# A change to a kernel

A Trainium2 kernel in Tile. Each change is traced through the code before it is run; then its result is given, and at the end why.

## The reference

~~~python
import numpy as np
import jax
import jax.numpy as jnp
def _softmax(x, axis=-1):
    return jax.nn.softmax(x, axis=axis)
def _gelu(x):
    return jax.nn.gelu(x, approximate=True)
def _silu(x):
    return jax.nn.silu(x)
def _sigmoid(x):
    return jax.nn.sigmoid(x)
def _layernorm(x, axis=-1, eps=1e-05):
    m = jnp.mean(x, axis=axis, keepdims=True)
    v = jnp.var(x, axis=axis, keepdims=True)
    return (x - m) / jnp.sqrt(v + eps)
def _scatter_add(tgt, idx, src, axis=0):
    return tgt.at[idx].add(src)
def _segment_sum(src, seg, n):
    return jax.ops.segment_sum(src, seg, n)
kernel_name = 'mk_adaln_ffn_d1_seqx_r4_c4f3bc'
def setup_inputs(seed: int=0):
    np.random.seed(seed)
    _w = jnp.asarray
    def _rec_inputs():
        import jax
        import jax.numpy as jnp
        _rk = jax.random.key(seed)
        x = -1.394e-06 + 0.9999 * jax.random.normal(jax.random.fold_in(_rk, 1), (8, 256, 512), jnp.float32)
        _lenS = 256 - jax.random.randint(jax.random.fold_in(_rk, 7), (8,), 0, max(1, 256 // 4) + 1, jnp.int32)
        _lenS2 = 256 - jax.random.randint(jax.random.fold_in(_rk, 8), (8,), 0, max(1, 256 // 4) + 1, jnp.int32)
        cond_2048 = -0.00499425 + 1.0058 * jax.random.normal(jax.random.fold_in(_rk, 11), (8, 512), jnp.float32)
        return (x, cond_2048)
    x, cond_2048 = _rec_inputs()
    def _L0_cond_setup():
        import jax, jax.numpy as jnp
        import numpy as np
        B, T, D = (16, 128, 512)
        key = jax.random.key(seed)
        k0, k1, k2, k3 = jax.random.split(key, 4)
        scale = 1.0 / np.sqrt(D)
        return {'initial_state': jax.random.normal(k0, (B, D), jnp.float32), 'inputs': jax.random.normal(k1, (B, T, D), jnp.float32), 'W_ih': jax.random.normal(k2, (D, 3 * D), jnp.float32) * scale, 'W_hh': jax.random.normal(k3, (D, 3 * D), jnp.float32) * scale, 'b_ih': jnp.zeros((3 * D,), jnp.float32), 'b_hh': jnp.zeros((3 * D,), jnp.float32)}
    _L0_cond_all = _L0_cond_setup()
    _L0_cond_in = {k: v for k, v in _L0_cond_all.items() if k in ('W_ih', 'W_hh', 'b_ih', 'b_hh')}
    del _L0_cond_all
    def _L0_ffn_setup():
        import jax, jax.numpy as jnp
        import numpy as np
        H = 512
        E = 8
        TOPK = 2
        I_MOE = 256
        I_SH = 1024
        def _silu_and_mul(gu):
            g, u = jnp.split(gu, 2, axis=-1)
            return jax.nn.silu(g) * u
        key = jax.random.key(seed)
        ks = jax.random.split(key, 6)
        s = lambda *sh: 1.0 / np.sqrt(sh[-2])
        hidden_states = jax.random.normal(ks[0], (2, 256, H), dtype=jnp.float32)
        w_gate = jax.random.normal(ks[1], (H, E), dtype=jnp.float32) * (1.0 / np.sqrt(H))
        w_gate_up = jax.random.normal(ks[2], (E, H, 2 * I_MOE), dtype=jnp.float32) * (1.0 / np.sqrt(H))
        w_down = jax.random.normal(ks[3], (E, I_MOE, H), dtype=jnp.float32) * (1.0 / np.sqrt(I_MOE))
        w_sh_gate_up = jax.random.normal(ks[4], (H, 2 * I_SH), dtype=jnp.float32) * (1.0 / np.sqrt(H))
        w_sh_down = jax.random.normal(ks[5], (I_SH, H), dtype=jnp.float32) * (1.0 / np.sqrt(I_SH))
        return {'hidden_states': hidden_states, 'w_gate': w_gate, 'w_gate_up': w_gate_up, 'w_down': w_down, 'w_sh_gate_up': w_sh_gate_up, 'w_sh_down': w_sh_down}
    _L0_ffn_all = _L0_ffn_setup()
    _L0_ffn_in = {k: v for k, v in _L0_ffn_all.items() if k in ('w_gate', 'w_gate_up', 'w_down', 'w_sh_gate_up', 'w_sh_down')}
    del _L0_ffn_all
    return {'x': x, 'cond_2048': cond_2048, 'L0_cond_W_ih': _L0_cond_in['W_ih'], 'L0_cond_W_hh': _L0_cond_in['W_hh'], 'L0_cond_b_ih': _L0_cond_in['b_ih'], 'L0_cond_b_hh': _L0_cond_in['b_hh'], 'L0_ffn_w_gate': _L0_ffn_in['w_gate'], 'L0_ffn_w_gate_up': _L0_ffn_in['w_gate_up'], 'L0_ffn_w_down': _L0_ffn_in['w_down'], 'L0_ffn_w_sh_gate_up': _L0_ffn_in['w_sh_gate_up'], 'L0_ffn_w_sh_down': _L0_ffn_in['w_sh_down']}
def reference(x, cond_2048, L0_cond_W_ih, L0_cond_W_hh, L0_cond_b_ih, L0_cond_b_hh, L0_ffn_w_gate, L0_ffn_w_gate_up, L0_ffn_w_down, L0_ffn_w_sh_gate_up, L0_ffn_w_sh_down):
    import jax
    import jax.numpy as jnp
    def _L0_cond_ref(initial_state, inputs, W_ih, W_hh, b_ih, b_hh):
        import jax, jax.numpy as jnp
        import numpy as np
        B, T, D = (16, 128, 512)
        def cell(h, x):
            gi = x @ W_ih + b_ih
            gh = h @ W_hh + b_hh
            i_r, i_z, i_n = jnp.split(gi, 3, axis=-1)
            h_r, h_z, h_n = jnp.split(gh, 3, axis=-1)
            r = jax.nn.sigmoid(i_r + h_r)
            z = jax.nn.sigmoid(i_z + h_z)
            n = jnp.tanh(i_n + r * h_n)
            h_new = (1.0 - z) * n + z * h
            return (h_new, h_new)
        xs = jnp.swapaxes(inputs, 0, 1)
        _, hs = jax.lax.scan(cell, initial_state, xs)
        return jnp.swapaxes(hs, 0, 1)
    def _L0_ffn_ref(hidden_states, w_gate, w_gate_up, w_down, w_sh_gate_up, w_sh_down):
        import jax, jax.numpy as jnp
        import numpy as np
        H = 512
        E = 8
        TOPK = 2
        I_MOE = 256
        I_SH = 1024
        def _silu_and_mul(gu):
            g, u = jnp.split(gu, 2, axis=-1)
            return jax.nn.silu(g) * u
        orig_shape = hidden_states.shape
        x = hidden_states.reshape(-1, orig_shape[-1])
        router_logits = x @ w_gate
        probs = jax.nn.softmax(router_logits, axis=-1)
        topk_w, topk_ids = jax.lax.top_k(probs, TOPK)
        topk_w = topk_w / jnp.sum(topk_w, axis=-1, keepdims=True)
        combine = jnp.sum(topk_w[..., None] * jax.nn.one_hot(topk_ids, E, dtype=x.dtype), axis=1)
        gu = jnp.einsum('th,ehf->etf', x, w_gate_up)
        act = _silu_and_mul(gu)
        eo = jnp.einsum('eti,eih->eth', act, w_down)
        routed = jnp.einsum('te,eth->th', combine, eo)
        shared = _silu_and_mul(x @ w_sh_gate_up) @ w_sh_down
        return (routed + shared).reshape(orig_shape)
    x = x + _L0_ffn_ref(_L0_cond_ref(cond_2048, x, L0_cond_W_ih, L0_cond_W_hh, L0_cond_b_ih, L0_cond_b_hh), L0_ffn_w_gate, L0_ffn_w_gate_up, L0_ffn_w_down, L0_ffn_w_sh_gate_up, L0_ffn_w_sh_down)
    return x
_drawn_inputs = setup_inputs
def setup_inputs(seed=0):
    import zlib
    import numpy as np
    out = dict(_drawn_inputs(seed))
    spreads = {'L0_cond_b_ih': (0.0, 0.1), 'L0_cond_b_hh': (0.0, 0.339)}
    factors = {}
    for name, (base, spread) in spreads.items():
        noise = np.random.default_rng([zlib.crc32(name.encode()), seed]).standard_normal(out[name].shape)
        drawn = base * np.exp(spread * noise) if base else spread * noise
        out[name] = jnp.asarray(drawn.astype(out[name].dtype))
    for name, factor in factors.items():
        out[name] = (out[name] * factor).astype(out[name].dtype)
    return out
~~~

## The kernel

This version passes the check below. Lines that stand in the diff are not repeated here, as marked.

~~~python
# ... lines 1 to 10 stand in the diff
PSUM = bass.MemoryType.PSUM
P = 128
# ... lines 13 to 18 stand in the diff
    tc: tile.TileContext,
    x: bass.AP,
    h0: bass.AP,
    w_ih: bass.AP,
    w_hh: bass.AP,
    b_ih: bass.AP,
    b_hh: bass.AP,
    w_gate: bass.AP,
    w_gate_up: bass.AP,
    w_down: bass.AP,
    w_sh_gate_up: bass.AP,
    w_sh_down: bass.AP,
    out: bass.AP,
):
    nc = tc.nc
    B, T, D = x.shape
    G3 = w_ih.shape[1]
    E = w_gate.shape[1]
    IM = w_down.shape[1]
    ISH = w_sh_down.shape[0]
# ... lines 39 to 84 stand in the diff
    h0v = h0.rearrange("b (q j i) -> b j q i", q=NQ, j=4)
    for j in range(4):
# ... lines 87 to 121 stand in the diff
        for q in range(NQ):
            nc.tensor.transpose(ps[:, q, :], x_tiles[k][:, q * P : (q + 1) * P], ident)
        xT = two.tile([P, NQ, P], F32, tag="xT", name=f"xT_{k}", bufs=1)
# ... lines 125 to 147 stand in the diff
    def open_gates(n):
        c, t = divmod(n, SC)
# ... lines 150 to 166 stand in the diff
                nc.tensor.matmul(
                    ps[32 * j : 32 * (j + 1), 0 : 3 * P].rearrange("p (a i) -> p a i", i=32),
                    hT[:, q, :],
                    whh_v[:, q, :, j, :],
                    start=False,
                    stop=(q == NQ - 1),
                    skip_group_check=True,
                )
        hf = h.rearrange("p q i -> p (q i)")
        rz = state.tile([P, 2 * P], F32, tag="rz", name=f"rz_{n}")
        nc.scalar.activation(rz, ps[:, 0 : 2 * P], AF.Sigmoid)
        nt = state.tile([P, P], F32, tag="nt", name=f"nt_{n}")
        nc.vector.tensor_tensor(nt, ps[:, 2 * P : 3 * P], rz[:, 0:P], ALU.mult)
        nc.vector.tensor_tensor(nt, seeds[c % NS][:, ts, 3 * P : 4 * P], nt, ALU.add)
        nn = state.tile([P, P], F32, tag="nn", name=f"nn_{n}")
        nc.scalar.activation(nn, nt, AF.Tanh)
        if n + 1 < T:
            open_gates(n + 1)
        omz = state.tile([P, P], F32, tag="omz", name=f"omz_{n}")
        nc.vector.tensor_scalar(omz, rz[:, P : 2 * P], -1.0, 1.0, ALU.mult, ALU.add)
        zh = state.tile([P, P], F32, tag="zh", name=f"zh_{n}")
        nc.vector.tensor_tensor(zh, rz[:, P : 2 * P], hf, ALU.mult)
        nc.vector.tensor_tensor(nn, omz, nn, ALU.mult)
        nc.vector.tensor_tensor(hf, nn, zh, ALU.add)
        transpose_state(n + 1)
        if t == 0:
            hc_of[k] = two.tile([P, NQ, P], F32, tag="hc", name=f"hc_{k}")
        nc.gpsimd.tensor_copy(
# ... lines 195 to 202 stand in the diff
            nc.tensor.matmul(ps, hc[:, q, :], wg[:, q, :], start=(q == 0), stop=(q == NQ - 1))
        lg = two.tile([P, E], F32, tag="lg", name=f"lg_{k}")
        nc.scalar.copy(lg, ps)
        of_j = lg.unsqueeze(1).broadcast_to([P, E, E])
        of_e = lg.unsqueeze(2).broadcast_to([P, E, E])
        gt = two.tile([P, E, E], F32, tag="gt", name=f"gt_{k}", bufs=1)
        eq = two.tile([P, E, E], F32, tag="eq", name=f"eq_{k}", bufs=1)
        nc.vector.tensor_tensor(gt, of_j, of_e, ALU.is_gt)
        nc.vector.tensor_tensor(eq, of_j, of_e, ALU.is_equal)
        nc.vector.tensor_tensor(eq, eq, before, ALU.mult)
# ... lines 213 to 323 stand in the diff
]
_OUTS = [((8, 256, 512), "float32")]
def kernel(**inputs):
    import numpy as _np
    import concourse.bacc as _bacc
    import concourse.tile as _tile
    from concourse import mybir as _mybir
    from concourse.bass_utils import run_bass_kernel_spmd as _run
    nc = _bacc.Bacc("TRN2", target_bir_lowering=False, num_devices=1)
    arrays, args = {}, []
    for name in _INS:
        a = _np.ascontiguousarray(inputs[name])
        arrays[f"in_{name}_dram"] = a
        args.append(nc.dram_tensor(f"in_{name}_dram", a.shape, _mybir.dt.from_np(a.dtype), kind="ExternalInput").ap())
    for i, (shape, dtype) in enumerate(_OUTS):
        dt = _mybir.dt.from_np(_np.dtype(dtype))
        args.append(nc.dram_tensor(f"out_{i}_dram", shape, dt, kind="ExternalOutput").ap())
    with _tile.TileContext(nc) as tc:
        kernel_body(tc, *args)
    r = _run(nc, [arrays], core_ids=[0])
    return r.results[0]["out_0_dram"]
~~~

## The check

Each version is built for the chip and then run in the instruction-level simulator with its race detector on. The run must end, and the outputs must be finite and agree with the reference within bounds. A version can fail by a data race, a semaphore race, a deadlock, NaN or inf, wrong values, a read of memory that it has not written, or a refusal by the build. The simulator fills memory that was never written with NaN and refuses most reads of bytes that still belong to an earlier tile. Tile gives a tile its slot at its first write; tiles of one tag take their slots in the order in which the code first writes them, while other ready work may be reordered; a deadlock over slots is found when the kernel is built.

## Change 1, to the kernel above

~~~diff
--- before.py
+++ after.py
@@ -1,10 +1,12 @@
+from collections import deque
 from contextlib import ExitStack
 import concourse.bass as bass
 import concourse.tile as tile
 from concourse import mybir
-from concourse.masks import make_identity
+from concourse.masks import make_identity, make_upper_triangular
 from concourse._compat import with_exitstack
 F32 = mybir.dt.float32
+I32 = mybir.dt.int32
 AF = mybir.ActivationFunctionType
 ALU = mybir.AluOpType
 AX = mybir.AxisListType
@@ -13,6 +15,7 @@
 TS = 16
 SC = 4
 NS = 2
+WINDOWS = (5, 5, 5)
 @with_exitstack
 def kernel_body(
     ctx: ExitStack,
@@ -39,46 +42,48 @@
     NQ = D // P
     NB = T // TS
     NSH = ISH // IM
-    NU = E + NSH
     NF = IM // P
     assert B * TS == P and D == 512 and G3 == 3 * D and IM == 256 and ISH % IM == 0
+    ends = [sum(WINDOWS[: w + 1]) for w in range(len(WINDOWS))]
+    assert ends[-1] < NB
+    WT = max(WINDOWS) * P
+    NT = (2 * WT - E) // P + E
+    NM = WT // P
+    n_tiles = [(2 * w * P - E) // P + E for w in WINDOWS]
+    def window_of(k):
+        return next((w for w, e in enumerate(ends) if k < e), None)
     const = ctx.enter_context(tc.tile_pool(name="const", bufs=1))
     wts = ctx.enter_context(tc.tile_pool(name="wts", bufs=1))
-    stream = ctx.enter_context(tc.tile_pool(name="stream", bufs=2))
-    xpool = ctx.enter_context(tc.tile_pool(name="xpool", bufs=4))
+    up_pool = ctx.enter_context(tc.tile_pool(name="up", bufs=2))
+    down_pool = ctx.enter_context(tc.tile_pool(name="down", bufs=3))
+    xpool = ctx.enter_context(tc.tile_pool(name="xpool", bufs=5))
+    one = ctx.enter_context(tc.tile_pool(name="one", bufs=1))
     state = ctx.enter_context(tc.tile_pool(name="state", bufs=1))
     two = ctx.enter_context(tc.tile_pool(name="two", bufs=2))
     three = ctx.enter_context(tc.tile_pool(name="three", bufs=3))
+    kept = ctx.enter_context(tc.tile_pool(name="kept", bufs=2 * max(WINDOWS) + 2))
     dram = ctx.enter_context(tc.tile_pool(name="dram", bufs=1, space=bass.MemoryType.DRAM))
     ps_gru = ctx.enter_context(tc.tile_pool(name="ps_gru", bufs=1, space=PSUM))
     ps_mm = ctx.enter_context(tc.tile_pool(name="ps_mm", bufs=3, space=PSUM))
     ps_t = ctx.enter_context(tc.tile_pool(name="ps_t", bufs=2, space=PSUM))
     ps_o = ctx.enter_context(tc.tile_pool(name="ps_o", bufs=1, space=PSUM))
+    ctx.enter_context(tc.manual_schedule())
     x_tiles = {}
     def load_x(k):
         xt = xpool.tile([P, D], F32, tag="x", name=f"x_{k}")
         for b in range(B):
             nc.sync.dma_start(xt[b * TS : (b + 1) * TS, :], x[b, k * TS : (k + 1) * TS, :])
         x_tiles[k] = xt
-    def load_w_ih(g, k):
-        t = stream.tile([P, NQ, D], F32, tag="stream", name=f"wih_{k}_{g}")
-        nc.sync.dma_start(t, w_ih[:, g * D : (g + 1) * D].rearrange("(q p) n -> p q n", p=P))
-        return t
-    def load_w_sh(c, k):
-        t = stream.tile([P, NQ, 2, IM], F32, tag="stream", name=f"wsh_{k}_{c}")
-        src = w_sh_gate_up.rearrange("(q p) (two c f) -> p q two c f", p=P, two=2, f=IM)
-        for two_i in range(2):
-            nc.sync.dma_start(t[:, :, two_i, :], src[:, :, two_i, c, :])
-        return t.rearrange("p q two f -> p q (two f)")
     load_x(0)
+    wih = wts.tile([P, NQ, G3], F32, name="wih")
+    for g in range(3):
+        nc.sync.dma_start(
+            wih[:, :, g * D : (g + 1) * D],
+            w_ih[:, g * D : (g + 1) * D].rearrange("(q p) n -> p q n", p=P),
+        )
     bias = const.tile([P, G3], F32, name="bias")
     nc.gpsimd.dma_start(bias, b_ih.partition_broadcast(P))
-    gi = const.tile([P, 4, 4, P], F32, name="gi")
-    gi_dram = [dram.tile([P, 4, 4 * P], F32, name=f"gid_{i}") for i in range(2)]
-    seeds = [const.tile([P, SC, 4 * P], F32, name=f"seeds_{i}") for i in range(NS)]
-    for sd in seeds:
-        nc.gpsimd.memset(sd, 0.0)
-    bias_h = stream.tile([P, G3], F32, tag="stream", name="bias_h")
+    bias_h = up_pool.tile([P, G3], F32, tag="wu", name="bias_h")
     nc.gpsimd.dma_start(bias_h, b_hh.partition_broadcast(P))
     h = state.tile([P, NQ, 32], F32, name="h")
     nc.vector.memset(h, 0.0)
@@ -87,35 +92,70 @@
         nc.gpsimd.dma_start(h[32 * j : 32 * j + B], h0v[:, j])
     whh = wts.tile([P, NQ, G3], F32, name="whh")
     for q in range(NQ):
-        nc.scalar.dma_start(whh[:, q, :], w_hh[q * P : (q + 1) * P, :])
+        nc.sync.dma_start(whh[:, q, :], w_hh[q * P : (q + 1) * P, :])
+    load_x(1)
     wg = wts.tile([P, NQ, E], F32, name="wg")
-    nc.scalar.dma_start(wg, w_gate.rearrange("(q p) e -> p q e", p=P))
-    w_up, w_dn = [], []
-    wshd = w_sh_down.rearrange("(c f p) n -> c p f n", p=P, f=NF)
-    for u in range(NU):
-        t = wts.tile([P, NF, D], F32, name=f"wdn_{u}")
-        if u < E:
-            wu = wts.tile([P, NQ, 2 * IM], F32, name=f"wup_{u}")
-            nc.scalar.dma_start(wu, w_gate_up[u].rearrange("(q p) n -> p q n", p=P))
-            w_up.append(wu)
-            nc.scalar.dma_start(t, w_down[u].rearrange("(f p) n -> p f n", p=P))
-        else:
-            nc.scalar.dma_start(t, wshd[u - E])
-        w_dn.append(t)
+    wsu = [wts.tile([P, NQ, 2, IM], F32, name=f"wsu_{c}") for c in range(NSH)]
+    wsd = [wts.tile([P, NF, D], F32, name=f"wsd_{c}") for c in range(NSH)]
+    def load_shared():
+        nc.sync.dma_start(wg, w_gate.rearrange("(q p) e -> p q e", p=P))
+        up = w_sh_gate_up.rearrange("(q p) (two c f) -> p q two c f", p=P, two=2, f=IM)
+        down = w_sh_down.rearrange("(c f p) n -> c p f n", p=P, f=NF)
+        for c in range(NSH):
+            for two_i in range(2):
+                nc.sync.dma_start(wsu[c][:, :, two_i, :], up[:, :, two_i, c, :])
+            nc.sync.dma_start(wsd[c], down[c])
     ident = const.tile([P, P], F32, name="ident")
     make_identity(nc, ident)
+    tri = const.tile([P, P], F32, name="tri")
+    make_upper_triangular(nc, tri, val=1.0, diag=False)
+    ones = const.tile([P, P], F32, name="ones")
+    nc.gpsimd.memset(ones, 1.0)
     before = const.tile([P, E, E], F32, name="before")
-    nc.vector.memset(before, 0.0)
-    for e in range(1, E):
-        nc.vector.memset(before[:, e, 0:e], 1.0)
-    nc.vector.tensor_tensor(bias[:, 0 : 2 * D], bias[:, 0 : 2 * D], bias_h[:, 0 : 2 * D], ALU.add)
+    upto = const.tile([P, E, E], F32, name="upto")
+    nc.gpsimd.memset(before, 0.0)
+    nc.gpsimd.memset(upto, 0.0)
+    for e in range(E):
+        if e:
+            nc.gpsimd.memset(before[:, e, 0:e], 1.0)
+        nc.gpsimd.memset(upto[:, e, 0 : e + 1], 1.0)
+    def counting(name, step, n, channel=0):
+        i = const.tile([P, n], I32, name=f"{name}_i")
+        nc.gpsimd.iota(i, [[step, n]], base=0, channel_multiplier=channel)
+        f = const.tile([P, n], F32, name=name)
+        nc.vector.tensor_copy(f, i)
+        return f
+    part = counting("part", 0, 1, channel=1)
+    first_row = counting("first_row", WT, E)
+    tile_no = counting("tile_no", 1, NT)
+    tile_row = counting("tile_row", P, NT)
+    full = counting("full", P, NM)
+    seeds = [const.tile([P, SC, 4 * P], F32, name=f"seeds_{i}") for i in range(NS)]
+    for sd in seeds:
+        nc.gpsimd.memset(sd, 0.0)
+    gi = const.tile([P, 4, 4, P], F32, name="gi")
+    gi_dram = [dram.tile([P, 4, 4 * P], F32, name=f"gid_{i}") for i in range(2)]
+    nc.vector.tensor_tensor(
+        bias[:, 0 : 2 * D], bias[:, 0 : 2 * D], bias_h[:, 0 : 2 * D], ALU.add
+    )
     nc.vector.tensor_copy(
         gi[:, :, 2, :].rearrange("p j (q i) -> p j q i", i=32),
         bias_h[:, 2 * D : G3].rearrange("p (q j i) -> p j q i", j=4, i=32),
     )
+    rows = [dram.tile([E * WT + P, D], F32, name=f"rows_{i}") for i in range(2)]
+    none = up_pool.tile([P, NQ * D], F32, tag="wu", name="none")
+    nc.gpsimd.memset(none, 0.0)
+    for r in rows:
+        nc.scalar.dma_start(
+            r[0 : E * WT, :].rearrange("(p n r) d -> p n (r d)", p=P, r=NQ),
+            none.unsqueeze(1).broadcast_to([P, E * WT // (P * NQ), NQ * D]),
+        )
+        nc.scalar.dma_start(r[E * WT :, :], none[:, 0:D])
     banks = [ps_gru.tile([P, 4 * P], F32, name=f"gates_{i}") for i in range(2)]
     for ps in banks:
-        nc.tensor.matmul(ps[:, 0 : 3 * P], seeds[0][:, 0, 0:P], bias[:, 0 : 3 * P], start=True, stop=True)
+        nc.tensor.matmul(
+            ps[:, 0 : 3 * P], seeds[0][:, 0, 0:P], bias[:, 0 : 3 * P], start=True, stop=True
+        )
     xT_of = {}
     def transpose_x(k):
         ps = ps_t.tile([P, NQ, P], F32, tag="tp", name=f"xTp_{k}")
@@ -125,23 +165,37 @@
         nc.scalar.copy(xT, ps)
         xT_of[k] = xT
     def project(k, g):
-        w = load_w_ih(g, k)
-        ps = ps_mm.tile([P, D], F32, tag="mm", name=f"gip_{k}_{g}")
-        for q in range(NQ):
-            nc.tensor.matmul(ps, xT_of[k][:, q, :], w[:, q, :], start=(q == 0), stop=(q == NQ - 1))
-        nc.vector.tensor_tensor(
-            gi[:, :, (0, 1, 3)[g], :].rearrange("p j (q i) -> p j q i", i=32),
-            ps.rearrange("p (q j i) -> p j q i", j=4, i=32),
-            bias[:, g * D : (g + 1) * D].rearrange("p (q j i) -> p j q i", j=4, i=32),
-            ALU.add,
-        )
-        if g == 2:
-            nc.sync.dma_start(
-                gi_dram[k % 2].rearrange("p j n -> p (j n)"),
-                gi.rearrange("p j a n -> p (j a n)"),
+        box = {}
+        def piece(q):
+            if q == 0:
+                box["ps"] = ps_mm.tile([P, D], F32, tag="mm", name=f"gip_{k}_{g}")
+            ps = box["ps"]
+            nc.tensor.matmul(
+                ps,
+                xT_of[k][:, q, :],
+                wih[:, q, g * D : (g + 1) * D],
+                start=(q == 0),
+                stop=(q == NQ - 1),
             )
+            if q < NQ - 1:
+                return
+            nc.vector.tensor_tensor(
+                gi[:, :, (0, 1, 3)[g], :].rearrange("p j (q i) -> p j q i", i=32),
+                ps.rearrange("p (q j i) -> p j q i", j=4, i=32),
+                bias[:, g * D : (g + 1) * D].rearrange("p (q j i) -> p j q i", j=4, i=32),
+                ALU.add,
+            )
+            if g == 2:
+                nc.sync.dma_start(
+                    gi_dram[k % 2].rearrange("p j n -> p (j n)"),
+                    gi.rearrange("p j a n -> p (j a n)"),
+                )
+                projected.add(k)
+        return [(MM, lambda q=q: piece(q)) for q in range(NQ)]
+    projected = set()
     def load_seeds(c):
         k, o = divmod(c * SC, TS)
+        assert k in projected
         src = gi_dram[k % 2].rearrange("(b t) j n -> b j t n", t=TS)
         for j in range(4):
             nc.sync.dma_start(seeds[c % NS][32 * j : 32 * j + B], src[:, j, o : o + SC, :])
@@ -150,17 +204,15 @@
         nc.scalar.copy(banks[n % 2][:, 0 : 3 * P], seeds[c % NS][:, t, 0 : 3 * P])
     hT_of = {}
     def transpose_state(n):
-        hT = two.tile([P, NQ, 32], F32, tag="hT", name=f"hT_{n}")
-        nc.vector.transpose(
-            hT.rearrange("p q b -> p (q b)"), h.rearrange("p q i -> p (q i)")
-        )
+        hT = three.tile([P, NQ, 32], F32, tag="hT", name=f"hT_{n}")
+        nc.vector.transpose(hT.rearrange("p q b -> p (q b)"), h.rearrange("p q i -> p (q i)"))
         hT_of[n] = hT
     whh_v = whh.rearrange("p q (a j i) -> p q a j i", j=4, i=32)
     hc_of = {}
     def step(n):
         k, t = divmod(n, TS)
+        c, ts = divmod(n, SC)
         ps = banks[n % 2]
-        c, ts = divmod(n, SC)
         hT = hT_of.pop(n)
         for q in range(NQ):
             for j in range(4):
@@ -195,8 +247,9 @@
             hc_of[k].rearrange("p q (b t) -> p q b t", t=TS)[:, :, :, t],
             hT_of[n + 1][:, :, 0:B],
         )
-    comb_of = {}
-    def route(k):
+    MM, TR = 0.86, 0.12
+    chosen, weight_of, comb_of, slots_of, count_of, rows_of = {}, {}, {}, {}, {}, {}
+    def choose(k):
         hc = hc_of[k]
         ps = ps_mm.tile([P, E], F32, tag="mm", name=f"lgp_{k}")
         for q in range(NQ):
@@ -213,111 +266,376 @@
         nc.vector.tensor_tensor(gt, gt, eq, ALU.add)
         rank = two.tile([P, E], F32, tag="rank", name=f"rank_{k}")
         nc.vector.tensor_reduce(rank, gt, AX.X, ALU.add)
-        first = two.tile([P, E], F32, tag="first", name=f"first_{k}")
-        second = two.tile([P, E], F32, tag="second", name=f"second_{k}")
-        nc.vector.tensor_scalar(first, rank, 0.0, None, ALU.is_equal)
-        nc.vector.tensor_scalar(second, rank, 1.0, None, ALU.is_equal)
+        ch = two.tile([P, 2, E], F32, tag="ch", name=f"ch_{k}")
+        for i in range(2):
+            nc.vector.tensor_scalar(ch[:, i, :], rank, float(i), None, ALU.is_equal)
+        chosen[k] = ch
         gap8 = two.tile([P, E], F32, tag="gap8", name=f"gap8_{k}")
-        nc.vector.tensor_tensor(gap8, first, second, ALU.subtract)
+        nc.vector.tensor_tensor(gap8, ch[:, 0, :], ch[:, 1, :], ALU.subtract)
         nc.vector.tensor_tensor(gap8, gap8, lg, ALU.mult)
         gap = two.tile([P, 1], F32, tag="gap", name=f"gap_{k}")
         nc.vector.tensor_reduce(gap, gap8, AX.X, ALU.add)
-        w2 = two.tile([P, 2], F32, tag="w2", name=f"w2_{k}")
+        w2 = kept.tile([P, 2], F32, tag="w2", name=f"w2_{k}")
         nc.scalar.activation(w2[:, 0:1], gap, AF.Sigmoid)
         nc.scalar.activation(w2[:, 1:2], gap, AF.Sigmoid, scale=-1.0)
-        comb = two.tile([P, E], F32, tag="comb", name=f"comb_{k}")
-        nc.vector.tensor_scalar(comb, first, w2[:, 0:1], None, ALU.mult)
-        nc.vector.scalar_tensor_tensor(comb, second, w2[:, 1:2], comb, ALU.mult, ALU.add)
+        weight_of[k] = w2
+    def combine_weights(k):
+        ch, w2 = chosen.pop(k), weight_of.pop(k)
+        comb = two.tile([P, E], F32, tag="comb", name=f"comb_{k}", bufs=1)
+        nc.vector.tensor_scalar(comb, ch[:, 0, :], w2[:, 0:1], None, ALU.mult)
+        nc.vector.scalar_tensor_tensor(comb, ch[:, 1, :], w2[:, 1:2], comb, ALU.mult, ALU.add)
         comb_of[k] = comb
+    def give_rows(k):
+        w = window_of(k)
+        ch = chosen.pop(k)
+        any_ = two.tile([P, E], F32, tag="any", name=f"any_{k}")
+        nc.vector.tensor_tensor(any_, ch[:, 0, :], ch[:, 1, :], ALU.add)
+        new = w not in count_of
+        if new:
+            count_of[w] = two.tile([P, E], F32, tag="count", name=f"count_{w}")
+            rows_of[w] = rows[w % 2]
+        ps = ps_mm.tile([P, E], F32, tag="mm", name=f"posp_{k}")
+        nc.tensor.matmul(ps, tri, any_, start=True, stop=new)
+        if not new:
+            nc.tensor.matmul(ps, ones, count_of[w], start=False, stop=True)
+        row = two.tile([P, E], F32, tag="row", name=f"row_{k}")
+        nc.vector.tensor_tensor(row, ps, first_row, ALU.add)
+        nc.vector.tensor_tensor(ch, ch, row.unsqueeze(1).broadcast_to([P, 2, E]), ALU.mult)
+        slf = two.tile([P, 2], F32, tag="slf", name=f"slf_{k}")
+        nc.vector.tensor_reduce(slf, ch, AX.X, ALU.add)
+        sl = kept.tile([P, 2], I32, tag="sl", name=f"sl_{k}")
+        nc.vector.tensor_copy(sl, slf)
+        slots_of[k] = sl
+        if new:
+            nc.vector.tensor_copy(count_of[w], any_)
+        else:
+            nc.vector.tensor_tensor(count_of[w], count_of[w], any_, ALU.add)
+    def send_rows(k):
+        hc = hc_of[k]
+        ps = ps_t.tile([P, D], F32, tag="tp", name=f"hrp_{k}")
+        for q in range(NQ):
+            nc.tensor.transpose(ps[:, q * P : (q + 1) * P], hc[:, q, :], ident)
+        hr = one.tile([P, NQ, P], F32, tag="hr", name=f"hr_{k}")
+        nc.scalar.copy(hr, ps.rearrange("t (p q) -> t q p", q=NQ))
+        for i in range(2):
+            nc.gpsimd.indirect_dma_start(
+                out=rows_of[window_of(k)][:, :],
+                out_offset=bass.IndirectOffsetOnAxis(ap=slots_of[k][:, i : i + 1], axis=0),
+                in_=hr.rearrange("t q p -> t (q p)"),
+                in_offset=None,
+            )
+    index_of = {}
+    def lay_tiles(w):
+        ps = ps_mm.tile([P, E], F32, tag="mm", name=f"cntp_{w}")
+        nc.tensor.matmul(ps, ones, count_of[w], start=True, stop=True)
+        more = two.tile([P, E, NM], F32, tag="more", name=f"more_{w}", bufs=1)
+        cnt = two.tile([P, E], F32, tag="cnt", name=f"cnt_{w}", bufs=1)
+        nc.vector.tensor_copy(cnt, ps)
+        nc.vector.tensor_tensor(
+            more,
+            cnt.unsqueeze(2).broadcast_to([P, E, NM]),
+            full.unsqueeze(1).broadcast_to([P, E, NM]),
+            ALU.is_gt,
+        )
+        nt = two.tile([P, E], F32, tag="nte", name=f"nte_{w}", bufs=1)
+        nc.vector.tensor_reduce(nt, more, AX.X, ALU.add)
+        ee = two.tile([P, E, E], F32, tag="ee", name=f"ee_{w}", bufs=1)
+        nc.vector.tensor_tensor(ee, upto, nt.unsqueeze(1).broadcast_to([P, E, E]), ALU.mult)
+        cum = two.tile([P, E], F32, tag="cum", name=f"cum_{w}", bufs=1)
+        nc.vector.tensor_reduce(cum, ee, AX.X, ALU.add)
+        past = two.tile([P, NT, E], F32, tag="past", name=f"past_{w}", bufs=1)
+        nc.vector.tensor_tensor(
+            past,
+            cum.unsqueeze(1).broadcast_to([P, NT, E]),
+            tile_no.unsqueeze(2).broadcast_to([P, NT, E]),
+            ALU.is_le,
+        )
+        ex = two.tile([P, NT], F32, tag="ex", name=f"ex_{w}", bufs=1)
+        nc.vector.tensor_reduce(ex, past, AX.X, ALU.add)
+        nc.vector.tensor_tensor(past, past, nt.unsqueeze(1).broadcast_to([P, NT, E]), ALU.mult)
+        rw = two.tile([P, NT], F32, tag="rw", name=f"rw_{w}", bufs=1)
+        nc.vector.tensor_reduce(rw, past, AX.X, ALU.add)
+        nc.vector.scalar_tensor_tensor(rw, rw, -float(P), tile_row, ALU.mult, ALU.add)
+        nc.vector.scalar_tensor_tensor(rw, ex, float(WT), rw, ALU.mult, ALU.add)
+        nc.vector.tensor_scalar(rw, rw, float(E * WT), part, ALU.min, ALU.add)
+        nc.vector.tensor_scalar(ex, ex, float(E - 1), float(P), ALU.min, ALU.mult)
+        nc.vector.tensor_scalar(ex, ex, part, None, ALU.add)
+        ix = two.tile([P, 2, NT], I32, tag="ix", name=f"ix_{w}")
+        nc.vector.tensor_copy(ix[:, 0, :], rw)
+        nc.vector.tensor_copy(ix[:, 1, :], ex)
+        index_of[w] = ix
+    rows_up = w_gate_up.rearrange("e (p q) n -> (e p) (q n)", q=NQ)
+    rows_down = w_down.rearrange("e (p f) n -> (e p) (f n)", f=NF)
     po_of = {}
-    def unit_stages(k, order, u):
-        box = {}
-        def up():
-            w = w_up[u] if u < E else load_w_sh(u - E, k)
-            hc = hc_of[k]
-            ps = ps_mm.tile([P, 2 * IM], F32, tag="mm", name=f"gu_{k}_{u}")
-            for q in range(NQ):
-                nc.tensor.matmul(ps, hc[:, q, :], w[:, q, :], start=(q == 0), stop=(q == NQ - 1))
-            act = three.tile([P, IM], F32, tag="act", name=f"act_{k}_{u}")
-            nc.scalar.activation(act, ps[:, 0:IM], AF.Sigmoid)
-            if u < E:
-                nc.vector.scalar_tensor_tensor(
-                    act, ps[:, 0:IM], comb_of[k][:, u : u + 1], act, ALU.mult, ALU.mult
-                )
-            else:
-                nc.vector.tensor_tensor(act, ps[:, 0:IM], act, ALU.mult)
+    def gated(ps, act, box, weight=None):
+        nc.scalar.activation(act, ps[:, 0:IM], AF.Sigmoid)
+        if weight is None:
+            nc.vector.tensor_tensor(act, ps[:, 0:IM], act, ALU.mult)
+        else:
+            nc.vector.scalar_tensor_tensor(act, ps[:, 0:IM], weight, act, ALU.mult, ALU.mult)
+        if box.get("turned"):
+            final = three.tile([P, IM], F32, tag="act2", name="act2", bufs=2)
+            nc.vector.tensor_tensor(
+                final.rearrange("t (f p) -> t p f", f=NF),
+                ps[:, IM : 2 * IM].rearrange("t (p f) -> t p f", f=NF),
+                act.rearrange("t (p f) -> t p f", f=NF),
+                ALU.mult,
+            )
+            box["act"] = final
+        else:
             nc.vector.tensor_tensor(act, ps[:, IM : 2 * IM], act, ALU.mult)
             box["act"] = act
+    def unit(name, box, lhs, w_up, w_down_, weight, done, before_=None):
+        def up(q):
+            if q == 0:
+                box["ps"] = ps_mm.tile([P, 2 * IM], F32, tag="mm", name=f"gu_{name}")
+            nc.tensor.matmul(box["ps"], lhs(q), w_up(q), start=(q == 0), stop=(q == NQ - 1))
+            if q == NQ - 1:
+                act = three.tile([P, IM], F32, tag="act", name=f"act_{name}")
+                gated(box["ps"], act, box, weight and weight())
         def turn():
-            ps = ps_t.tile([P, NF, P], F32, tag="tp", name=f"actTp_{k}_{u}")
+            ps = ps_t.tile([P, NF, P], F32, tag="tp", name=f"actTp_{name}")
             for f in range(NF):
                 nc.tensor.transpose(ps[:, f, :], box["act"][:, f * P : (f + 1) * P], ident)
-            actT = two.tile([P, NF, P], F32, tag="actT", name=f"actT_{k}_{u}")
+            actT = two.tile([P, NF, P], F32, tag="actT", name=f"actT_{name}")
             nc.scalar.copy(actT, ps)
             box["actT"] = actT
-        def down():
-            if order == 0:
+        def down(f):
+            done(f, box["actT"][:, f, :], w_down_(f))
+        return (
+            [(NQ * TR, before_)] if before_ else [],
+            [(MM, lambda q=q: up(q)) for q in range(NQ)],
+            [(NF * TR, turn)],
+            [(MM, lambda f=f: down(f)) for f in range(NF)],
+        )
+    def into_block(k, order, n):
+        def done(f, lhs, rhs):
+            if order == 0 and f == 0:
                 po_of[k] = ps_o.tile([P, D], F32, tag="po", name=f"po_{k}")
-            for f in range(NF):
-                nc.tensor.matmul(
-                    po_of[k],
-                    box["actT"][:, f, :],
-                    w_dn[u][:, f, :],
-                    start=(order == 0 and f == 0),
-                    stop=(order == NU - 1 and f == NF - 1),
-                )
-            if order == NU - 1:
+            last = order == n - 1 and f == NF - 1
+            nc.tensor.matmul(po_of[k], lhs, rhs, start=(order == 0 and f == 0), stop=last)
+            if last:
                 xt = x_tiles.pop(k)
                 nc.vector.tensor_tensor(xt, po_of.pop(k), xt, ALU.add)
-                for b in range(B):
-                    nc.gpsimd.dma_start(
-                        out[b, k * TS : (k + 1) * TS, :], xt[b * TS : (b + 1) * TS, :]
-                    )
-        return up, turn, down
-    waiting = []
-    def advance(stages=None):
+                if window_of(k) is None:
+                    store(k, xt)
+                else:
+                    sum_dram[k] = dram.tile([P, D], F32, name=f"sum_{k}")
+                    nc.sync.dma_start(sum_dram[k][:, :], xt)
+        return done
+    sum_dram = {}
+    def store(k, xt):
+        for b in range(B):
+            nc.sync.dma_start(out[b, k * TS : (k + 1) * TS, :], xt[b * TS : (b + 1) * TS, :])
+    def shared_unit(k, c, n):
+        return unit(
+            f"s{c}_{k}",
+            {},
+            lambda q: hc_of[k][:, q, :],
+            lambda q: wsu[c][:, q].rearrange("p two f -> p (two f)"),
+            lambda f: wsd[c][:, f, :],
+            None,
+            into_block(k, c, n),
+        )
+    def dense_unit(k, e, n):
+        box = {}
+        def fetch():
+            box["wu"] = up_pool.tile([P, NQ, 2 * IM], F32, tag="wu", name=f"wue_{e}")
+            box["wd"] = down_pool.tile([P, NF, D], F32, tag="wd", name=f"wde_{e}")
+            nc.sync.dma_start(box["wu"], w_gate_up[e].rearrange("(q p) n -> p q n", p=P))
+            nc.sync.dma_start(box["wd"], w_down[e].rearrange("(f p) n -> p f n", p=P))
+        fetches.append((box, fetch))
+        return unit(
+            f"e{e}_{k}",
+            box,
+            lambda q: hc_of[k][:, q, :],
+            lambda q: box["wu"][:, q, :],
+            lambda f: box["wd"][:, f, :],
+            lambda: comb_of[k][:, e : e + 1],
+            into_block(k, NSH + e, n),
+            before_=lambda: next_fetch(box),
+        )
+    fetches = deque()
+    def next_fetch(box=None):
+        if box is None:
+            fetched = [b for b, _ in fetches if "wu" in b]
+            if not fetches or fetched:
+                return
+            fetches[0][1]()
+            return
+        while fetches and fetches[0][0] is not box:
+            raise AssertionError("order of units")
+        fetches.popleft()
+        if fetches:
+            fetches[0][1]()
+    def tile_unit(w, i):
+        box = {"turned": True}
+        def fetch():
+            ix = index_of[w]
+            box["xr"] = two.tile([P, D], F32, tag="xr", name=f"xr_{w}_{i}")
+            box["wu"] = up_pool.tile([P, NQ, 2 * IM], F32, tag="wu", name=f"wut_{w}_{i}")
+            box["wd"] = down_pool.tile([P, NF, D], F32, tag="wd", name=f"wdt_{w}_{i}")
+            for dst, src, at in (
+                (box["xr"], rows_of[w][:, :], ix[:, 0, i : i + 1]),
+                (box["wu"].rearrange("p q n -> p (q n)"), rows_up, ix[:, 1, i : i + 1]),
+                (box["wd"].rearrange("p f n -> p (f n)"), rows_down, ix[:, 1, i : i + 1]),
+            ):
+                nc.gpsimd.indirect_dma_start(
+                    out=dst,
+                    out_offset=None,
+                    in_=src,
+                    in_offset=bass.IndirectOffsetOnAxis(ap=at, axis=0),
+                )
+        def before_():
+            ps = ps_t.tile([P, NQ, P], F32, tag="tp", name=f"xrTp_{w}_{i}")
+            for q in range(NQ):
+                nc.tensor.transpose(ps[:, q, :], box["xr"][:, q * P : (q + 1) * P], ident)
+            xrT = one.tile([P, NQ, P], F32, tag="xrT", name=f"xrT_{w}_{i}")
+            nc.scalar.copy(xrT, ps)
+            box["xrT"] = xrT
+            next_fetch(box)
+        def done(f, lhs, rhs):
+            if f == 0:
+                box["y"] = ps_mm.tile([P, D], F32, tag="mm", name=f"yp_{w}_{i}")
+            nc.tensor.matmul(box["y"], lhs, rhs, start=(f == 0), stop=(f == NF - 1))
+            if f == NF - 1:
+                y = one.tile([P, D], F32, tag="y", name=f"y_{w}_{i}")
+                nc.vector.tensor_copy(y, box["y"])
+                nc.gpsimd.indirect_dma_start(
+                    out=rows_of[w][:, :],
+                    out_offset=bass.IndirectOffsetOnAxis(
+                        ap=index_of[w][:, 0, i : i + 1], axis=0
+                    ),
+                    in_=y,
+                    in_offset=None,
+                )
+        fetches.append((box, fetch))
+        return unit(
+            f"t{i}_{w}",
+            box,
+            lambda q: box["xrT"][:, q, :],
+            lambda q: box["wu"][:, q, :],
+            lambda f: box["wd"][:, f, :],
+            None,
+            done,
+            before_=before_,
+        )
+    def collect(k):
+        box = {}
+        def gather():
+            box["x"] = two.tile([P, D], F32, tag="sum", name=f"sumx_{k}")
+            nc.sync.dma_start(box["x"], sum_dram[k][:, :])
+            for i in range(2):
+                box[i] = one.tile([P, D], F32, tag=f"got{i}", name=f"got{i}_{k}")
+                nc.gpsimd.indirect_dma_start(
+                    out=box[i],
+                    out_offset=None,
+                    in_=rows_of[window_of(k)][:, :],
+                    in_offset=bass.IndirectOffsetOnAxis(ap=slots_of[k][:, i : i + 1], axis=0),
+                )
+        def add():
+            xt, w2 = box["x"], weight_of.pop(k)
+            for i in range(2):
+                nc.vector.scalar_tensor_tensor(
+                    xt, box[i], w2[:, i : i + 1], xt, ALU.mult, ALU.add
+                )
+            store(k, xt)
+        return gather, add
+    queue = deque()
+    pipe = []
+    def feed(stages):
+        for u in list(pipe):
+            queue.extend(u.pop(0))
+            if not u:
+                pipe.remove(u)
         if stages is not None:
-            waiting.append(list(stages))
-        for w in waiting:
-            w.pop(0)()
-        waiting[:] = [w for w in waiting if w]
-    ffn_order = [E, 0, 1, E + 1, 2, 3, E + 2, 4, 5, E + 3, 6, 7]
-    def window_units(k):
-        ffn = []
-        if k > 0:
-            ffn = [unit_stages(k - 1, o, u) for o, u in enumerate(ffn_order)]
-        if k + 1 < NB:
-            for g, at in zip(range(3), (2, 5, 8)):
-                ffn.insert(min(at, len(ffn)), (lambda g=g: project(k + 1, g),))
-        return ffn
+            before_, up, turn, down = stages
+            queue.extend(before_)
+            queue.extend(up)
+            pipe.append([turn, down])
+    def fill():
+        while queue:
+            queue.popleft()[1]()
+    later = deque()
+    def then(work):
+        queue.append((0.0, work))
     transpose_x(0)
     for g in range(3):
-        project(0, g)
-    load_x(1)
+        for _, work in project(0, g):
+            work()
     transpose_state(0)
     for c in range(NS):
         load_seeds(c)
     open_gates(0)
-    for k in range(NB + 1):
-        units = window_units(k)
-        if k < NB:
-            for t in range(TS):
-                n = k * TS + t
-                step(n)
-                if (n + 1) % SC == 0 and (n + 1) // SC + NS - 1 < T // SC:
-                    load_seeds((n + 1) // SC + NS - 1)
-                if t == 0:
-                    if k + 1 < NB:
-                        transpose_x(k + 1)
-                    if k > 0:
-                        route(k - 1)
-                if t == TS // 2 and k + 2 < NB:
-                    load_x(k + 2)
-                advance(units.pop(0) if units else None)
-        else:
-            route(k - 1)
-            while units or waiting:
-                advance(units.pop(0) if units else None)
+    load_shared()
+    tiles = deque()
+    for k in range(NB):
+        if k + 1 < NB:
+            queue.append((NQ * TR, lambda k=k: transpose_x(k + 1)))
+        if k > 0:
+            queue.append((0.3, lambda k=k: choose(k - 1)))
+            queue.append((0.2, lambda k=k: give_rows(k - 1)))
+            queue.append((NQ * TR, lambda k=k: send_rows(k - 1)))
+        opens = k in ends
+        if opens:
+            w = ends.index(k)
+            queue.append((0.1, lambda w=w: lay_tiles(w)))
+            last = k + (WINDOWS[w + 1] if w + 1 < len(WINDOWS) else 1)
+            assert not tiles
+            tiles.extend(tile_unit(w, i) for i in range(n_tiles[w]))
+            dense = [dense_unit(NB - 1, e, NSH + E) for e in range(E)] if last == NB else []
+        n_now = -(-len(tiles) // (last - k)) if tiles else 0
+        mine = [tiles.popleft() for _ in range(n_now)]
+        others = [project(k + 1, g) for g in range(3)] if k + 1 < NB else []
+        if k > 0:
+            others += [shared_unit(k - 1, c, NSH) for c in range(NSH)]
+        order = []
+        for n, u in enumerate(others):
+            order.append(u)
+            upto_now = (n + 1) * len(mine) // len(others)
+            if not opens:
+                order += mine[sum(any(o is m for m in mine) for o in order) : upto_now]
+        if opens:
+            order += mine
+        for u in order:
+            if opens and u is others[-1]:
+                then(next_fetch)
+            if isinstance(u, list):
+                queue.extend(u)
+            else:
+                feed(u)
+        if mine and not tiles:
+            for _ in range(2):
+                feed(None)
+            for kk in range(ends[w] - WINDOWS[w], ends[w]):
+                then(lambda kk=kk: later.extend(collect(kk)))
+        total = sum(cost for cost, _ in queue)
+        done = 0.0
+        for t in range(TS):
+            n = k * TS + t
+            step(n)
+            if (n + 1) % SC == 0 and (n + 1) // SC + NS - 1 < T // SC:
+                load_seeds((n + 1) // SC + NS - 1)
+            if t == TS // 2 and k + 2 < NB:
+                load_x(k + 2)
+            if later:
+                later.popleft()()
+            target = total * min(1.0, (t + 1) / (TS if k else TS - SC - 1))
+            while queue and done < target:
+                cost, work = queue.popleft()
+                work()
+                done += cost
+        fill()
+    k = NB - 1
+    choose(k)
+    combine_weights(k)
+    next_fetch()
+    for u in [*(shared_unit(k, c, NSH + E) for c in range(NSH)), *dense, None, None]:
+        if later:
+            later.popleft()()
+        feed(u)
+        fill()
+    assert not later and not fetches and not pipe
 _INS = [
     "x", "cond_2048", "L0_cond_W_ih", "L0_cond_W_hh", "L0_cond_b_ih", "L0_cond_b_hh",
     "L0_ffn_w_gate", "L0_ffn_w_gate_up", "L0_ffn_w_down", "L0_ffn_w_sh_gate_up", "L0_ffn_w_sh_down",
~~~

### Trace

1. The diff, hunk by hunk.
- Imports: `deque`, `make_upper_triangular`, `I32`; `WINDOWS = (5, 5, 5)`.
- Setup: `ends`, `WT`, `NT`, `NM`, `n_tiles`; pool `stream` is replaced by `up` (2), `down` (3), `one` (1), `kept` (12); `xpool` goes to 5; `tc.manual_schedule()`; resident `wih`; `bias_h` moves to tag `wu`.
- Weights: resident routed weights go, `wsu`/`wsd` come; constants `tri`, `ones`, `upto`, iota tables; DRAM `rows[0..1]` zeroed from `none` (tag `wu`).
- `project` returns pieces costed with `MM`; `projected` guards `load_seeds`.
- `hT` moves to pool `three`.
- `route` splits into `choose`, `combine_weights`, `give_rows`, `send_rows`, `lay_tiles`.
- Units (`shared_unit`, `dense_unit`, `tile_unit`), `collect`, `sum_dram`, and a new main loop with `queue`, `pipe`, `later`, `fetches`.

2. Constants. NB = 16, NQ = 4, NSH = 4, NF = 2, ends = [5, 10, 15], WT = 640, NT = 1272 // 128 + 8 = 17, NM = 5, n_tiles = 17 each. `rows` has 5248 rows. `MM` is assigned before `project(0, g)` is called. The zeroing view has n = 5120 / 512 = 10, equal to the broadcast count.

3. SBUF per partition, in KiB. Resident: `wih` 24, `whh` 24, `wsu` 4×8 = 32, `wsd` 4×4 = 16. `up` 2×8 = 16, `down` 3×4 = 12, `xpool` 10. `one`: `hr`, `xrT`, `y`, `got0`, `got1` = 10. `const`: `bias` 6, `seeds` 16, `gi` 8, `ident`/`tri`/`ones` 1.5, small about 1. `state` 3.5. `two`: `xT` 2, `hc` 4, `actT` 2, `xr` 4, `sum` 4, small about 3. `three`: `hT` 1.5, `act` 3, `act2` 2. `kept` about 1. The sum is about 206.5, within 5 of the roughly 208 that the Trainium skill, SBUF — State Buffer, gives as usable. In bytes: the large items are 202 KiB = 206848. Small ones at 32-byte granularity: `wg` 128, `const` about 960, `kept` 768, `two` about 2300 (`gt`, `eq`, `ee` 768, `past` 544, `more` 160, `ix` 320, the rest about 900, so nearer 2700). Total about 211400, against about 212,800. It fits by about 1.5 KiB. PSUM stays 2 + 3 + 2 + 1 = 8 banks.

4. Is `projected` set in time? `load_seeds((n+1)//4 + 1)` at n = 16k + 11 gives c = 4k + 4, block k + 1. For k = 0 the target divides by 11, so at t = 10 the queue is drained. For k ≥ 1 the projections must be emitted by t = 10, when done ≥ 11/16 of total. k = 1: prefix 0.48 + 0.3 + 0.2 + 0.48 = 1.46, projections 10.32, shared about 17.7; 11.78 of 29.5 is 40 %. k = 6: tiles 5 blocks of 4, 4, 3, 3, 3; `upto_now` for n = 0, 1 is 0, 1, so one tile precedes projection 2; well under 69 %. The assert holds.

5. Name `last`: read only `if tiles`, first set at k = 5 as 10, then 15, then at k = 15 as 16 = NB, which builds `dense`. At k = 15 all 17 tiles are taken; `others` is four shared units.

6. The `fetches` chain. At k = 5, `then(next_fetch)` before the last shared unit fetches tile 0, after `lay_tiles` ran earlier in the queue. Each `before_` pops its box and fetches the next. The last tile of window 0 (k = 9) leaves the deque empty. At k = 15 the dense entries follow the 17 tiles, so tile 16's `before_` fetches dense 0; the closing `next_fetch()` finds `"wu" in b` and returns. Dense 7 empties the deque.

7. Slots. `wu`: fetch of i+1 happens in `before_` of i, while i−1's up-matmuls are already emitted; two live, two slots. `bias_h` and `none` have their readers emitted in setup. `wd`: `feed(i)` emits down(i−2), turn(i−1), then `before_`; live are i−1, i, i+1 = 3 slots. With a shared unit between, fewer are live. `mm`: a down uses `y` over two consecutive pieces, an up over four; `step` allocates no `mm` tile in the printed lines. `po` (1): block k−1's fourth unit may be left in `pipe`, but finishes by feed 2 of the next block; the new block's first down comes at feed 3 or later. Closed. For block 14 at k = 15 the tiles flush it. `x`: at k, t = 8, x(k−2) to x(k+2) at most, five slots. `hc` (2): hc_k is written at t = 0 into the slot of hc_{k−2}, whose last readers are ups and `send_rows` drained by `fill()` in block k−1. `kept`: w2 of 0..4 live until block 10; w2_0..w2_10 is 11 of 12.

8. `later`. After the last tile and two `feed(None)`, every scatter of window w is emitted before `collect`. Ten entries are popped mostly in the next block's 16 steps. `sum_dram[4]` is written in block 6 at the latest, before block 9's end. For window 2, ten entries meet 4 + 8 + 2 = 14 closing trips. `sum_dram[14]` is written during block 15.

9. Reuse of `rows[0]` by window 2. `send_rows(10)` runs in block 11; collects of window 0 are emitted by block 10, t ≤ 9. Both access `rows[...][:, :]`, so the write follows the gathers by Tile's tracking. Window 1's collects end in block 15. Rows unfilled in window 2 hold stale finite outputs; they are recomputed and never collected.

10. Indices. `tri` as lhsT with entries k < m counts earlier tokens, if upper means row < column; the opposite sense would still give unique positions within the count. `ones @ count` adds earlier blocks. Rows e·640 + pos < 5120 and unique. Tile row = 640·ex + 128·(i − tiles past); surplus tiles have ex = 8 and row ≥ 5120, clamped to 5120 plus `part`: distinct, zeroed rows. Tiles needed ≤ (1280 + 8·127) // 128 = 17. Expert row min(ex, 7)·128 + p < 1024.

11. Layouts. `hc[p, q]` holds feature q·128 + p; `ps` column q·128 + p is that feature for token t. The copy `nc.scalar.copy(hr, ps.rearrange("t (p q) -> t q p", q=NQ))` gives hr[t, q, p] = feature 4p + q. After the transposes xrT[p, q] is feature 4p + q, and `rows_up` "e (p q) n" puts row 4p + q at partition p, slot q. They agree. `final[(f p)]` holds inner 2p + f, matching `rows_down`. The collected `y` is in natural order and weighted by `w2`.

12. Operands. Each VectorE op takes at most one PSUM tensor; GpSimd touches only SBUF and DRAM. `transpose_x(k+1)` at block 1 needs x_2, loaded in block 0 at t = 8. `load_shared()` precedes first use in block 1.

13. Weighing. No certain fault turned up. The residual risks are the SBUF margin of about 1.5 KiB and ordering under `manual_schedule` of the indirect scatters and gathers on `rows`, the riskiest new access, closed by the whole-tensor view `rows_of[w][:, :]` on both sides and the zero fill from `none`. The forecast is a pass.

Verdict before the run: it passes the check (chance of passing: 62 in 100).

### Result

The version passed the check. It also gave the right result on a Trainium2 chip.

## Why change 1 passed

A near version produced NaN or inf:

~~~text
NonfiniteError: rows_0_913 has 44544 nan elements, 67.96875% of the runs that the gather moves
~~~

From that version to this one:

~~~diff
--- before.py
+++ after.py
@@ -64,5 +64,4 @@
     kept = ctx.enter_context(tc.tile_pool(name="kept", bufs=2 * max(WINDOWS) + 2))
     dram = ctx.enter_context(tc.tile_pool(name="dram", bufs=1, space=bass.MemoryType.DRAM))
-    dram2 = ctx.enter_context(tc.tile_pool(name="dram2", bufs=2, space=bass.MemoryType.DRAM))
     ps_gru = ctx.enter_context(tc.tile_pool(name="ps_gru", bufs=1, space=PSUM))
     ps_mm = ctx.enter_context(tc.tile_pool(name="ps_mm", bufs=3, space=PSUM))
@@ -144,4 +143,13 @@
         bias_h[:, 2 * D : G3].rearrange("p (q j i) -> p j q i", j=4, i=32),
     )
+    rows = [dram.tile([E * WT + P, D], F32, name=f"rows_{i}") for i in range(2)]
+    none = up_pool.tile([P, NQ * D], F32, tag="wu", name="none")
+    nc.gpsimd.memset(none, 0.0)
+    for r in rows:
+        nc.scalar.dma_start(
+            r[0 : E * WT, :].rearrange("(p n r) d -> p n (r d)", p=P, r=NQ),
+            none.unsqueeze(1).broadcast_to([P, E * WT // (P * NQ), NQ * D]),
+        )
+        nc.scalar.dma_start(r[E * WT :, :], none[:, 0:D])
     banks = [ps_gru.tile([P, 4 * P], F32, name=f"gates_{i}") for i in range(2)]
     for ps in banks:
@@ -286,5 +294,5 @@
         if new:
             count_of[w] = two.tile([P, E], F32, tag="count", name=f"count_{w}")
-            rows_of[w] = dram2.tile([E * WT + P, D], F32, tag="rows", name=f"rows_{w}")
+            rows_of[w] = rows[w % 2]
         ps = ps_mm.tile([P, E], F32, tag="mm", name=f"posp_{k}")
         nc.tensor.matmul(ps, tri, any_, start=True, stop=new)
@@ -359,5 +367,5 @@
     rows_up = w_gate_up.rearrange("e (p q) n -> (e p) (q n)", q=NQ)
     rows_down = w_down.rearrange("e (p f) n -> (e p) (f n)", f=NF)
-    po_of, results_of = {}, {}
+    po_of = {}
     def gated(ps, act, box, weight=None):
         nc.scalar.activation(act, ps[:, 0:IM], AF.Sigmoid)
@@ -494,10 +502,6 @@
                 y = one.tile([P, D], F32, tag="y", name=f"y_{w}_{i}")
                 nc.vector.tensor_copy(y, box["y"])
-                if w not in results_of:
-                    results_of[w] = dram2.tile(
-                        [E * WT + P, D], F32, tag="results", name=f"results_{w}"
-                    )
                 nc.gpsimd.indirect_dma_start(
-                    out=results_of[w][:, :],
+                    out=rows_of[w][:, :],
                     out_offset=bass.IndirectOffsetOnAxis(
                         ap=index_of[w][:, 0, i : i + 1], axis=0
@@ -527,5 +531,5 @@
                     out=box[i],
                     out_offset=None,
-                    in_=results_of[window_of(k)][:, :],
+                    in_=rows_of[window_of(k)][:, :],
                     in_offset=bass.IndirectOffsetOnAxis(ap=slots_of[k][:, i : i + 1], axis=0),
                 )
~~~

The weakest place is the `xr` gather in `tile_unit`'s `fetch`. It always reads 128 rows of `rows_of[w]` at `ix[:, 0, i : i + 1]`, while `send_rows` writes only one row per token and chosen expert. An expert's last tile is therefore usually partly filled, and surplus tiles are clamped to the 128 rows from `E * WT` = 5120, which `send_rows` never writes.

The setup block keeps these reads legal. `nc.gpsimd.memset(none, 0.0)` and the two `nc.scalar.dma_start` calls zero all 5248 rows of both buffers, and `rows_of[w] = rows[w % 2]` uses exactly those buffers. On reuse by window 2 the unfilled rows hold earlier finite values, and `collect` reads only rows named in `slots_of`.

The near version took `rows_of[w]` from a fresh `dram2.tile` with no fill. Its message names `rows_0_913` with 44544 NaN elements: 44544 / 512 = 87 rows, and 87 / 128 = 67.96875%. That is likely one partial tile with 41 tokens and 87 unwritten rows.

The deciding rule is the simulator's: memory never written holds NaN, and the message shows that a gather moving it is refused. The near version on a chip: not run.

The trace in hindsight. Steps 10 and 13 decided it by naming the zero fill; partly filled tiles in windows 0 and 1, the near version's likely failure, were never traced.

False steps, none changing the outcome:
- Step 3, "202 KiB = 206848": 201.5 KiB = 206336. `const` "about 960" is 1088. The total is 211072, so the margin is about 1,750 bytes, not "about 1.5 KiB" (also step 13).
- Step 4, "about 17.7": 17.92, so "29.5" is 29.7; the 40 % stands.
- Step 5, "read only `if tiles`": also read in `last == NB`.
- Step 7, "11 of 12": ten; `choose(10)` runs in block 11, after window 0's collects.

Steps 9 and 13 assumed tracking under `manual_schedule`; step 10 guessed `tri`'s sense. The pass and the chip run settle the tracking doubt and the SBUF fit; they leave `tri`'s sense open, since either sense gives unique positions.

To carry over. When a change gathers fixed 128-row tiles from a DRAM buffer that a data-dependent scatter fills only partly, check that every row an index can name, padding and clamp rows included, is written before the first gather.
